# A change to a kernel

A Trainium2 kernel in Tile. Each change is traced through the code before it is run; then its result is given, and at the end why.

## The kernel

This version passes the check below. Parts that the changes do not touch are left out, as marked.

~~~python
import math
from contextlib import ExitStack
import concourse.bass as bass
import concourse.tile as tile
from concourse import bass_isa, mybir
from concourse.masks import make_identity
from concourse._compat import with_exitstack
F32 = mybir.dt.float32
BF16 = mybir.dt.bfloat16
FP8 = mybir.dt.float8e4
I32 = mybir.dt.int32
AF = mybir.ActivationFunctionType
ALU = mybir.AluOpType
AX = mybir.AxisListType
PSUM = bass.MemoryType.PSUM
P = 128
D = 256
S = 64
TG = 4
NTOK = TG * P
# ... lines 21 to 25 left out
class Linear:
# ... lines 27 to 31 left out
        self.bias = new([D], BF16, "l2_fb")
        dec.load(self.bias, dec.ins["l2_fb"].broadcast_to([P, D]))
        col = dec.small(1, "wmax", bufs=1)
        nc.vector.tensor_reduce(col, w, AX.XY, ALU.max, apply_absolute_value=True)
        self.ws, rws = self.all_max(col, "w")
        self.wq = new([2, D], FP8, "wq")
        nc.vector.tensor_scalar(self.wq, w, rws, None, ALU.mult, saturate=False)
# ... lines 39 to 57 left out
    def parts(self, g, pool, bank):
        nc, dec = self.nc, self.dec
        x, st = dec.X[g], {}
        def turn():
            st["ps"] = [dec.transpose4([x[:, t, c * P : (c + 1) * P] for t in range(TG)], "xt") for c in range(2)]
        def quantized():
            st["xq"] = pool.tile([P, 2, NTOK], FP8, tag="xq8", name="xq8", bufs=1)
            for c in range(2):
                nc.vector.tensor_scalar(st["xq"][:, c, :], st["ps"][c], self.rxs, None, ALU.mult, saturate=False)
        def tiles(t0):
            ps = bank("o8").rearrange("p (t d) -> p t d", t=2)
            for i in range(2):
                at = (t0 + i) * P
# ... lines 71 to 78 left out
        ends = dec.normalized_parts(x, x)
        return [turn, quantized, lambda: tiles(0), lambda: tiles(2), *ends]
class L1Ffn:
    EPS = 1e-8
    def __init__(self, dec, shared):
        self.dec, self.nc, self.shared, self.state = dec, dec.nc, shared, {}
        self.ident = shared.tile([P, P], BF16, tag="ident", name="ident")
        self.nc.vector.tensor_copy(self.ident, dec.ident)
    def load(self):
        dec, names = self.dec, ("l1_wg", "l1_wu", "l1_wd")
        self.raw = [dec.weight(name) for name in names]
        both = dec.ring.tile([P, 2, WCOLS], BF16, tag="w", name="l1_signs")
        self.out = [both[:, 0], both[:, 1], self.raw[2]]
        self.signs = []
        for w, out, name in zip(self.raw, self.out, names):
            n = dec.ins[name].shape[1]
            dec.load(w.rearrange("p (c n) -> p c n", n=n), dec.ins[name].rearrange("(c p) n -> p c n", p=P))
            self.signs.append(out.rearrange("p (c n) -> p c n", n=n))
# ... lines 97 to 108 left out
    def quantize(self, g, pool=None):
# ... lines 110 to 114 left out
        st = {}
# ... lines 116 to 136 left out
    def turn(self, g, banks, row_banks, pool=None):
        nc, dec, pool = self.nc, self.dec, pool or self.shared
        xq, am = self.state[g]
        flat = lambda ps: ps if len(ps.shape) == 2 else ps.rearrange("p i n -> p (i n)")
        ps = flat(banks).bitcast(BF16).rearrange("p (c n) -> p c n", c=2)
        for c in range(2):
            for t in range(TG):
                nc.tensor.transpose(ps[:, c, t * P : (t + 1) * P], xq[:, t, c * P : (c + 1) * P], self.ident)
        xt = pool.tile([P, 2, NTOK], BF16, tag="xt", name="xt")
        nc.scalar.copy(xt, ps)
        ps = flat(row_banks)
        for t in range(TG):
            nc.tensor.matmul(
                ps[:, t * P : (t + 1) * P], am[:, t : t + 1].broadcast_to([P, P]), dec.ident, start=True, stop=True
            )
        rows = pool.tile([P, NTOK], F32, tag="rows", name="rows")
        nc.scalar.copy(rows, ps)
        self.state[g] = xt, rows, am
class Decoder:
    def __init__(self, ctx, tc, ins, out):
        self.ctx, self.tc, self.nc = ctx, tc, tc.nc
        self.ins, self.out = ins, out
        self.n_groups = ins["x"].shape[0] // NTOK
        self.turn = 0
    def pool(self, ctx, name, bufs=2, **kw):
        return ctx.enter_context(self.tc.tile_pool(name=name, bufs=bufs, **kw))
    def copy(self, out, in_):
        self.turn ^= 1
        if self.turn:
            self.nc.scalar.copy(out, in_)
        else:
            self.nc.vector.tensor_copy(out, in_)
    def bank(self, name, tag="mm", bufs=4):
        return self.psum.tile([P, 512], F32, tag=tag, name=name, bufs=bufs)
    def small(self, n, tag, bufs=6):
        return self.smallp.tile([P, n], F32, tag=tag, name=tag, bufs=bufs)
    def rsqrt(self, out, in_, scale, eps):
        nc = self.nc
        nc.vector.tensor_scalar(out, in_, scale, eps, ALU.mult, ALU.add)
        n = out.shape[-1]
        nc.gpsimd.tensor_tensor(out, out, self.neg_half[:, :n], ALU.pow)
    def transpose4(self, in_blocks, name):
        ps = self.bank(name, tag="tr", bufs=2)
# ... lines 180 to 182 left out
    def transposed(self, src, pool, tag, bufs=None):
        xt = pool.tile([P, 2, NTOK], F32, tag=tag, name=tag, bufs=bufs)
# ... lines 185 to 188 left out
    def mean_rstd(self, src, n_tiles, eps):
        nc = self.nc
        n = src.shape[-1]
        parts = (n + 511) // 512
        st = self.smallp.tile([P, n_tiles, 6 * parts], F32, tag="bnst", name="bnst", bufs=4)
        mv = self.smallp.tile([P, n_tiles, 2], F32, tag="bnmv", name="bnmv", bufs=4)
# ... lines 195 to 200 left out
        rstd = self.small(n_tiles, "rstd", bufs=4)
        self.rsqrt(rstd, mv[:, :, 1], 1.0, eps)
        return mv, rstd
    def layernorm(self, out, z, eps=1e-5):
        mv, rstd = self.mean_rstd(z, TG, eps)
# ... lines 206 to 212 left out
    def normalized_parts(self, out, z):
        nc, st = self.nc, {}
        def statistics():
            mv, rstd = self.mean_rstd(z, TG, 1e-5)
            st["mv"], st["rstd"] = mv, rstd
        def apply():
            nb = self.small(TG, "nmr", bufs=4)
            rstd = st["rstd"]
            nc.vector.scalar_tensor_tensor(nb, st["mv"][:, :, 0], -1.0, rstd, ALU.mult, ALU.mult)
            for t in range(TG):
                nc.scalar.activation(
                    out[:, t, :], z[:, t, :], AF.Identity, bias=nb[:, t : t + 1], scale=rstd[:, t : t + 1]
                )
        return [statistics, apply]
    def softmax_rows(self, p, scores, n, scale, sums):
        nc = self.nc
        nb = self.small(n, "nb", bufs=8)
        nc.vector.tensor_reduce(nb, scores, AX.X, ALU.max, negate=True)
        if scale != 1.0:
            nc.vector.tensor_scalar_mul(nb, nb, scale)
        for i in range(n):
            nc.scalar.activation(
# ... lines 235 to 237 left out
                bias=nb[:, i : i + 1],
                scale=scale,
                accum_out=sums[:, i : i + 1],
            )
    def pipeline(self, items, stages):
        state = {}
# ... lines 244 to 250 left out
    def weight(self, name, dtype=F32):
        return self.ring.tile([P, WCOLS], dtype, tag="w", name=name)
    def load(self, out, in_):
        self.nc.sync.dma_start(out=out, in_=in_)
# ... lines 255 to 266 left out
    def add_row(self, ps, row, start=False, stop=True):
        self.nc.tensor.matmul(ps, self.ones_row, row, start=start, stop=stop)
    def run(self, layers):
        tc, nc, ctx = self.tc, self.nc, self.ctx
        self.const = self.pool(ctx, "const", 1)
        self.smallp = self.pool(ctx, "small", 4)
        self.xpool = self.pool(ctx, "xpool", 1)
        self.ring = self.pool(ctx, "ring", 8)
        self.X, self.CT, self.l3_rows = [], [], []
        for g in range(self.n_groups):
            xg = self.xpool.tile([P, TG, D], F32, tag=f"x{g}", name=f"x{g}")
            self.load(xg, self.ins["x"][g * NTOK : (g + 1) * NTOK, :].rearrange("(t p) d -> p t d", p=P))
            self.X.append(xg)
# ... lines 280 to 282 left out
        for g in range(self.n_groups):
            ct = self.xpool.tile([P, 2, NTOK], F32, tag=f"ct{g}", name=f"ct{g}")
            self.load(
                ct, self.ins["ctxT"][:, g * NTOK : (g + 1) * NTOK].rearrange("(c p) n -> p c n", p=P)
            )
            self.CT.append(ct)
# ... lines 289 to 292 left out
        for n in layers:
            with ExitStack() as lctx:
                self.psum = self.pool(lctx, f"psum{n}", 2, space=PSUM, reuse_waits="tile")
                steps[n](lctx)
        for g in range(self.n_groups):
            for t in range(TG):
                at = g * NTOK + t * P
                nc.sync.dma_start(out=self.out[at : at + P, :], in_=self.X[g][:, t, :])
    def constants(self):
# ... lines 302 to 314 left out
        self.same = new(P, "same")
        nc.gpsimd.memset(self.same, NEG)
        for b in range(2):
            nc.gpsimd.memset(self.same[b * S : (b + 1) * S, b * S : (b + 1) * S], 0.0)
# ... lines 319 to 323 left out
        for b in range(2):
            nc.gpsimd.memset(self.tri[b * S : (b + 1) * S, b * S : (b + 1) * S], 1.0)
        keep(self.tri, [[1, P]], 0, -1, 0.0)
        self.causal64 = new(S, "causal64")
        nc.gpsimd.memset(self.causal64, 0.0)
        for b in range(2):
            keep(self.causal64[b * S : (b + 1) * S, :], [[-1, S]], 0, 1, NEG)
        self.in16 = new(8, "in16")
        nc.gpsimd.memset(self.in16, 1.0)
        keep(self.in16, [[-16, 8]], 0, 1, 0.0)
        keep(self.in16, [[16, 8]], 15, -1, 0.0)
        self.in8 = new(4, "in8")
        nc.gpsimd.memset(self.in8, 1.0)
        for r in range(4):
# ... lines 338 to 343 stand in the diff
        self.l0w = [
            w[:, a : a + n].rearrange("p (c n) -> p c n", c=2)
            for a, n in ((0, 256), (256, 32), (288, 512), (800, 512))
        ]
        for t, name in zip(self.l0w, ("l0_kw", "l0_vw", "l0_qw", "l0_ow")):
            self.load(t, ins[name].rearrange("(c p) n -> p c n", p=P))
        self.l0b = self.column("l0_kb"), self.column("l0_qb", 2), self.spread(self.const, "l0_vb", 16)
    def l0_attn(self, ctx):
        nc, ins = self.nc, self.ins
        wk8, wv, wq, wo = self.l0w
        kb, qb, vb = self.l0b
        wk = ctx.enter_context(self.tc.tile_pool(name="l0a", bufs=2, reuse_waits="tile"))
# ... lines 356 to 358 left out
        mask = wk.tile([P, 4, S], BF16, tag="mask", name="mask", bufs=1)
        nc.vector.tensor_copy(mask, self.causal64.unsqueeze(1).broadcast_to([P, 4, S]))
        pair, kbp = (wk.tile([P, 2], F32, tag=n, name=n, bufs=1) for n in ("pair", "kbp"))
        in16 = self.in16.rearrange("p (r i) -> p i r", i=2)
        nc.vector.tensor_reduce(pair, in16, AX.X, ALU.add)
        nc.vector.tensor_scalar(kbp, pair, kb, None, ALU.mult)
        half = lambda b: slice(b * S, (b + 1) * S)
        rows = lambda r: slice(32 * r, 32 * r + 32)
        wide = lambda a: a.unsqueeze(2).broadcast_to([P, 16, S])
        groups, state = {}, {}
        def prepare(g):
            xt = wk.tile([P, 2, NTOK], F32, tag="xt", name="xt", bufs=1)
# ... lines 371 to 373 left out
            xb = wk.tile([P, TG, D], F32, tag="xb", name="xb", bufs=2)
            z = wk.tile([P, TG, D], F32, tag="z", name="z", bufs=2)
            groups[g] = qT, kbd, vbd, xb, z
            def turn():
                for c in range(2):
                    ps = self.transpose4([self.X[g][:, t, c * P : (c + 1) * P] for t in range(TG)], "xt")
                    nc.scalar.copy(xt[:, c, :], ps)
# ... lines 381 to 385 left out
            def keys_values():
                ps = projected(lambda c: wk8[:, c, :])
                for i in range(2):
                    nc.scalar.activation(
                        kbd[:, i, :], ps, AF.Identity, bias=kbp[:, i : i + 1], scale=pair[:, i : i + 1]
# ... lines 391 to 401 left out
                nc.vector.tensor_tensor(v, psv, vb.unsqueeze(1).broadcast_to([P, TG, 16]), ALU.add)
                for b in range(2):
                    nc.sync.dma_start(out=vs[half(b)], in_=v[half(1 - b)])
                groups[g, "v"] = v, vs
            def queries(h):
                if h == 0:
                    nc.gpsimd.tensor_tensor(xb, self.X[g], ob.unsqueeze(1).broadcast_to([P, TG, D]), ALU.add)
                else:
                    v, vs = groups.pop((g, "v"))
                    for h2 in range(2):
                        for b in range(2):
                            nc.gpsimd.tensor_copy(
                                vbd[half(h2), :, b, 16 * h2 : 16 * h2 + 16], (v if b == h2 else vs)[half(h2)]
                            )
                ps = projected(lambda c: wq[:, c, h * P : (h + 1) * P])
                nc.scalar.activation(qT[:, h, :], ps, AF.Identity, bias=qb[:, h : h + 1])
            return [turn, keys_values, lambda: queries(0), lambda: queries(1)]
        def scores(g, t):
            qT, kbd = groups[g][:2]
            ps = self.psum.tile([P, 4, 512], F32, tag="s", name="s", bufs=1)[:, :, : 4 * S]
            for r in range(4):
                nc.tensor.matmul(ps[:, r, :], ident, mask.rearrange("p h k -> p (h k)"), start=True, stop=False)
            for h in range(2):
                for b in range(2):
                    at = t * P + b * S
                    for r in range(4):
                        nc.tensor.matmul(
                            ps[half(b), r, h * P : (h + 1) * P].rearrange("p (i k) -> p i k", i=2),
                            qT[rows(r), h, at : at + S], kbd[rows(r), :, at : at + S],
                            start=False, stop=h == 1,
                        )
            s4 = ps.rearrange("p r (i k) -> p r i k", k=S)
            s = wk.tile([P, 4, 4, S], F32, tag="s", name="s", bufs=4)
            mx = self.small(16, "mx16")
            mx4 = mx.rearrange("p (r i) -> p r i", r=4)
            nc.vector.tensor_reduce(mx4, s4, AX.X, ALU.max)
            nc.vector.tensor_tensor(s, s4, mx4.unsqueeze(3).broadcast_to([P, 4, 4, S]), ALU.subtract)
            return s
        def exponentials(s):
            nc.scalar.activation(s, s, AF.Exp, scale=0.25)
        def probabilities(s):
            s3 = s.rearrange("p r i k -> p (r i) k")
            sm = self.small(16, "sm16")
            nc.vector.tensor_reduce(sm, s3, AX.X, ALU.add)
            nc.vector.reciprocal(sm, sm)
            nc.gpsimd.tensor_tensor(s3, s3, wide(sm), ALU.mult)
        def turned(s):
            pts = []
            for h in range(2):
                ps = self.transpose4(
                    [s[:, r, 2 * h : 2 * h + 2, :].rearrange("p i k -> p (i k)") for r in range(4)], "pt"
                )
                pt = wk.tile([P, 4, P], F32, tag="pt", name="pt", bufs=4)
                nc.scalar.copy(pt.rearrange("p j q -> p (j q)"), ps)
                pts.append(pt)
            return pts
        def values(g, t, pts):
            vbd = groups[g][2]
            pso = self.bank("ot", tag="ot", bufs=1)
            for h in range(2):
                for b in range(2):
                    for j in range(4):
                        nc.tensor.matmul(
                            pso[32 * j : 32 * j + 32, h * P + b * S : h * P + (b + 1) * S],
                            vbd[:, t, b, :], pts[h][:, j, half(b)], start=True, stop=True,
                        )
            ot = wk.tile([P, 2, P], F32, tag="ot", name="ot")
            nc.scalar.copy(ot.rearrange("p h q -> p (h q)"), pso[:, : 2 * P])
            return ot
        def output(g, t, ot):
            ps = self.bank("o", tag="acc", bufs=1)
            for h in range(2):
                nc.tensor.matmul(ps[:, :D], ot[:, h, :], wo[:, h, :], start=h == 0, stop=h == 1)
# ... lines 475 to 530 stand in the diff
        if g % 2 == 0:
            self.cn = self.weight("cn").rearrange("p (g t d) -> p g t d", g=2, t=TG)
        cn = self.cn[:, g % 2]
        self.load(cn, self.ins["ctx"][g * NTOK : (g + 1) * NTOK, :].rearrange("(t p) d -> p t d", p=P))
        return cn
    def l0_both(self, ctx):
        nc, ins = self.nc, self.ins
# ... lines 538 to 546 stand in the diff
            ("l0_wu", "l0_su", HID, 2),
            ("l0_wd", "l0_sd", D, HC),
        ):
            sc = self.spread(wk, sc_name, n)
            raw = self.weight(name, I32)
            full = ins[name].shape[0] // P
            r3 = raw[:, : parts * n].rearrange("p (c n) -> p c n", c=parts)
            w3 = raw.bitcast(F32)[:, : parts * n].rearrange("p (c n) -> p c n", c=parts)
            self.load(r3[:, :full, :], ins[name][: full * P, :].rearrange("(c p) n -> p c n", p=P))
            blocks = [(slice(0, P), c) for c in range(full)]
            if full < parts:
                rest = slice(0, ins[name].shape[0] - full * P)
                self.load(r3[rest, full, :], ins[name][full * P :, :])
                blocks.append((rest, full))
            for rows, c in blocks:
                nc.vector.scalar_tensor_tensor(
                    w3[rows, c, :], r3[rows, c, :], -128.0, sc[rows], ALU.add, ALU.mult
                )
# ... lines 565 to 638 stand in the diff
            n = min(P, HID - h0)
            pg, pu = self.bank("gate", tag="gu", bufs=3), self.bank("up", tag="gu", bufs=3)
            for ps, w in ((pg, wg), (pu, wu)):
                for c in range(2):
                    nc.tensor.matmul(ps[:n], w[:, c, h0 : h0 + n], xt[:, c, :], start=c == 0, stop=c == 1)
            h = wk.tile([P, NTOK], F32, tag="hid", name="hid", bufs=4)
            nc.scalar.activation(h[:n], pg[:n], AF.Silu)
            nc.vector.tensor_tensor(h[:n], h[:n], pu[:n], ALU.mult)
            state[g, "h", i] = h, n
        def down(g, i):
            h, n = state.pop((g, "h", i))
            if i == 0:
                state[g, "acc"] = [
                    self.psum.tile([P, 2, D], F32, tag="acc", name="acc", bufs=2) for _ in range(2)
                ]
            for t in range(TG):
                nc.tensor.matmul(
                    state[g, "acc"][t // 2][:, t % 2, :], h[:n, t * P : (t + 1) * P], wd[:n, i, :],
                    start=i == 0 and t % 2 == 0, stop=i == HC - 1, skip_group_check=True,
                )
            if i < HC - 1:
                return
# ... lines 661 to 674 stand in the diff
                if behind:
                    behind()
                if u - 1 in at:
# ... lines 678 to 713 stand in the diff
        nc.vector.tensor_copy(ident, self.ident)
        mask = wk.tile([P, TG, P], BF16, tag="mask", name="mask", bufs=1)
        nc.vector.tensor_copy(mask, self.same.unsqueeze(1).broadcast_to([P, TG, P]))
        flat = lambda a: a.rearrange("p t n -> p (t n)")
        state = {}
        def ring(name):
            return self.bank(name, tag="tr", bufs=3)
        def rows_turned(g):
            xt = wk.tile([P, 2, NTOK], F32, tag="xt", name="xt")
            for c, copy in enumerate((nc.scalar.copy, nc.vector.tensor_copy)):
# ... lines 724 to 726 left out
                copy(xt[:, c, :], ps)
            xb = wk.tile([P, TG, D], F32, tag="xb", name="xb", bufs=3)
            nc.gpsimd.tensor_tensor(xb, self.X[g], bo.unsqueeze(1).broadcast_to([P, TG, D]), ALU.add)
            state[g] = xt, xb
        def keys_values(g):
            xt, xb = state[g]
            out = []
            for name, w_, b_ in (("kT", wkk, bk), ("vT", wvv, bv)):
# ... lines 735 to 738 left out
                nc.scalar.activation(t_, ps, AF.Identity, bias=b_)
                out.append(t_)
            state[g] = *out, xb
        def scores(g):
            kT, vT, xb = state[g]
            ps = self.bank("s", tag="s", bufs=1)
            for t in range(TG):
                cols = slice(t * P, (t + 1) * P)
                nc.tensor.matmul(
                    ps[:, cols], vT[:, cols], kT[:, cols], start=t == 0, stop=False, skip_group_check=True
                )
            nc.tensor.matmul(ps, ident, flat(mask), start=False, stop=True, skip_group_check=True)
            s, sm = wk.tile([P, TG, P], F32, tag="s", name="s"), self.small(TG, "sm4")
            self.softmax_rows(s, ps.rearrange("p (t i) -> p t i", t=TG), TG, 1.0 / DH, sm)
            nc.vector.reciprocal(sm, sm)
            ps = ring("v")
            for t in range(TG):
                nc.tensor.transpose(ps[:, t * P : (t + 1) * P], vT[:, t * P : (t + 1) * P], self.ident)
            v = wk.tile([P, TG, DH], F32, tag="v", name="v")
            nc.scalar.copy(flat(v), ps)
            state[g] = s, sm, v, xb
        def turned(g):
            ps = ring("pt")
            for t in range(TG):
                nc.tensor.transpose(ps[:, t * P : (t + 1) * P], state[g][0][:, t, :], self.ident)
            pt = wk.tile([P, TG, P], F32, tag="pt", name="pt")
            nc.vector.tensor_copy(flat(pt), ps)
            return pt
        def values(g, pt):
            v, ps = state[g][2], ring("ot")
            for t in range(TG):
                nc.tensor.matmul(ps[:, t * P : (t + 1) * P], v[:, t, :], pt[:, t, :], start=True, stop=True)
            ot = wk.tile([P, NTOK], F32, tag="ot", name="ot")
            nc.scalar.copy(ot, ps)
            return ot
        def output(g, ot):
            _, sm, _, xb = state.pop(g)
            z = wk.tile([P, TG, D], F32, tag="z", name="z")
            for t in range(TG):
                if t % 2 == 0:
                    ps = self.psum.tile([P, 2, D], F32, tag="acc", name="o", bufs=2)
                nc.tensor.matmul(ps[:, t % 2, :], ot[:, t * P : (t + 1) * P], wo, start=True, stop=True)
# ... lines 781 to 785 left out
        with self.tc.manual_schedule(engines={mybir.EngineType.PE}):
            for i in range(n + 2):
                if i < n:
                    rows_turned(i)
                if i >= 2:
                    pt = turned(i - 2)
# ... lines 792 to 797 left out
    def l1_both(self, ctx):
        shared = self.pool(ctx, "l1b", 1)
        later, first = [], L1Ffn(self, shared)
        for body in (self.l1_xattn, self.l1_ffn):
            with ExitStack() as part:
                self.psum = self.pool(part, "psum_" + body.__name__, 2, space=PSUM, reuse_waits="tile")
                body(part, shared, later, first)
    def l1_xattn(self, ctx, shared, later, first):
        nc, ins = self.nc, self.ins
        wk = self.pool(ctx, "l1x", 2)
        bank = lambda name: self.psum.tile([P, 2, D], F32, tag="b", name=name, bufs=8)
        gamma = self.spread(self.const, "l1_gamma", 1)
        scale = 1.0 / math.sqrt(8.0)
        NB = 4
        both = [self.weight(f"l1x{i}").rearrange("p (i j c) -> p i j c", i=2, j=4) for i in range(NB)]
        xr, cr = [w[:, 0] for w in both], [w[:, 1] for w in both]
        vt = [wk.tile([P, 2, 16, 32], F32, tag=f"vt{i}", name="vt", bufs=1) for i in range(2)]
# ... lines 815 to 831 left out
        state = {}
        def load(g, t):
            i = (g * TG + t) % NB
            if t == 0:
                nc.sync.dma_start(out=xd[g].rearrange("(t p) d -> p t d", p=P), in_=self.X[g])
            for r in range(4):
                rows = slice(t * P + 32 * r, t * P + 32 * r + 32)
                part = slice(32 * r, 32 * r + 8)
                self.load(
                    cr[i][part],
                    ins["ctx"][g * NTOK + rows.start : g * NTOK + rows.stop, :].rearrange("(j d) c -> d j c", d=8),
                )
                self.load(xr[i][part], xd[g][rows, :].rearrange("(j d) c -> d j c", d=8))
            self.load(xr[i][8:P:32].rearrange("r j q -> r (j q)"), none)
# ... lines 846 to 882 left out
        def values(g, t):
            v = vt[t % 2]
            src = self.CT[g][:, :, t * P : (t + 1) * P].rearrange("p c (h d) -> p c h d", d=8)
            for c in range(2):
                nc.gpsimd.tensor_copy(v[:, c, :, :8], src[:, c])
# ... lines 888 to 900 left out
        def store(i):
# ... lines 902 to 911 left out
            if t == TG - 1:
                sm = shared.tile([NH, D], F32, tag="sm", name="sm", bufs=2)
# ... lines 914 to 918 left out
        NH = 16 * TG
# ... lines 920 to 934 left out
        def normalized(g):
            z = state.pop((g, "z"))
            mv, rstd = self.mean_rstd(z, TG, 1e-5)
# ... lines 938 to 941 left out
        tiles = [(g, t) for g in range(self.n_groups) for t in range(TG)]
# ... lines 943 to 946 left out
        before, turn, wait, units = None, None, 0, 0
        first.load()
        ahead = first.weights() + first.quantize(0) + [lambda: first.turn(0, bank("xt"), bank("rows"))]
        with self.tc.manual_schedule(engines=engines):
            for step in range(n + 2):
# ... lines 952 to 970 left out
                turn = new
# ... lines 972 to 974 left out
    def quantized_rows(self, out, src, n_tiles, n, eps, work, levels):
        nc = self.nc
        mv, rstd = self.mean_rstd(src, n_tiles, eps)
# ... lines 978 to 982 left out
        nc.vector.tensor_reduce(am, work, AX.X, ALU.max, apply_absolute_value=True)
# ... lines 984 to 986 left out
        for t in range(n_tiles):
            w, st, rt = work[:, t, :], s[:, t : t + 1], am[:, t : t + 1]
# ... lines 989 to 995 left out
    def l1_ffn(self, ctx, shared, later, first):
        nc = self.nc
        HC = 8
        wk = ctx.enter_context(self.tc.tile_pool(name="l1f", bufs=2, reuse_waits="tile"))
        wg, wu, wd = first.signs
        state = first.state
# ... lines 1002 to 1012 left out
        def down(g, i):
            h = state.pop((g, i))
            if i == 0:
                state[g, "acc"] = [
                    self.psum.tile([P, 2, D], F32, tag="acc", name="acc", bufs=2) for _ in range(2)
# ... lines 1018 to 1032 left out
        with self.tc.manual_schedule(engines={mybir.EngineType.PE}):
            units = [(g, i) for g in range(self.n_groups) for i in range(HC)]
            parts, wait = [], 0
# ... lines 1036 to 1053 left out
    def l2_l3(self, ctx):
        shared = self.pool(ctx, "l2s", 1)
        linear = Linear(self, shared)
        for body in (self.l2_mix, self.l3_attn):
            with ExitStack() as part:
                self.psum = self.pool(part, "psum_" + body.__name__, 2, space=PSUM, reuse_waits="tile")
                body(part, linear)
    def l2_mix(self, ctx, linear):
        nc, ins = self.nc, self.ins
        EPS, HC, NB = 1.1920929e-07, 8, NTOK // S
        wk = self.pool(ctx, "l2m", 2)
# ... lines 1065 to 1080 left out
        state = {}
        def bank(name):
            return self.bank(name, tag="a", bufs=3)
        def turned(src, out, c):
            ps = bank("tr")
            for t in range(TG):
                nc.tensor.transpose(ps[:, t * P : (t + 1) * P], src[:, t, c * P : (c + 1) * P], self.ident)
            nc.scalar.copy(out, ps)
# ... lines 1089 to 1097 left out
            xt = wk.tile([P, 2, NTOK], F32, tag="xt", name="xt")
# ... lines 1099 to 1154 left out
                    self.psum.tile([P, 2, D], F32, tag="acc", name="acc", bufs=2) for _ in range(2)
# ... lines 1156 to 1199 left out
                def sums(c=c, e=e, ev=ev, pq=pq):
                    nc.vector.tensor_tensor(
                        ev, e[:, 2:4, :], v[:, c, :].unsqueeze(1).broadcast_to([P, 2, NTOK]), ALU.mult
                    )
                    nc.gpsimd.memset(pq[:, :, 0:1], 0.0)
                    for i, add in enumerate((ev[:, 1, :], e[:, 3, :])):
                        nc.vector.tensor_tensor_scan(pq[:, i, 1:], e[:, 1, :], add, 0.0, ALU.mult, ALU.add)
# ... lines 1207 to 1212 left out
                def divided(c=c, pq=pq):
                    nc.vector.reciprocal(pq[:, 1, :NTOK], pq[:, 1, :NTOK])
                    nc.vector.tensor_tensor(y[:, c, :], pq[:, 0, :NTOK], pq[:, 1, :NTOK], ALU.mult)
# ... lines 1216 to 1271 left out
    def heads_transposed(self, wk, src, tag, scale=None, bufs=2):
        ps = self.transpose4([src[:, h, :] for h in range(4)], tag)
# ... lines 1274 to 1281 left out
    def project(self, ps, lhs, w, cols, bias=None):
# ... lines 1283 to 1288 left out
        ps = self.bank("s")
# ... lines 1290 to 1296 left out
        sm = self.small(4, "smh")
# ... lines 1298 to 1302 left out
        pt = self.heads_transposed(wk, s, "pt")
        ps = self.bank("pv")
# ... lines 1305 to 1335 left out
        half = lambda b: slice(b * S, (b + 1) * S)
# ... lines 1337 to 1342 left out
        bias = pool.tile([P, 16, S], F32, tag="bias", name="bias", bufs=1)
# ... lines 1344 to 1349 left out
    def l3_attn(self, ctx, linear):
        nc = self.nc
        EPS = 1e-5
        wk = ctx.enter_context(self.tc.tile_pool(name="l3a", bufs=2, reuse_waits="tile"))
        wq, wkk, wp, wv = (self.big_weight(n) for n in ("l3a_wq", "l3a_wk", "l3a_wproj", "l3a_wv"))
# ... lines 1355 to 1357 left out
        half = lambda b: slice(b * S, (b + 1) * S)
        wide = lambda a, n: a.unsqueeze(2).broadcast_to([P, a.shape[1], n])
        steps = [(g, t, hb) for g in range(self.n_groups) for t in range(TG) for hb in range(2)]
        xts, zs, state, accs = {}, {}, {}, {}
# ... lines 1362 to 1395 left out
        def turn(i, u):
            qT = self.heads_transposed(wk, state.pop((i, "q", u)), "qT", bufs=3)
            kT = self.heads_transposed(wk, state.pop((i, "k", u)), "kT", both, bufs=3)
            state[i, "T", u] = qT, kT
# ... lines 1400 to 1419 left out
        def turned(i):
            s = state[i, "s"][0]
            ps = self.transpose4([s[:, 2 * j : 2 * j + 2, :].rearrange("p h k -> p (h k)") for j in range(4)], "pt")
            pt = wk.tile([P, 4, P], F32, tag="pt", name="pt")
            self.copy(pt.rearrange("p j q -> p (j q)"), ps)
            state[i, "pt"] = pt
# ... lines 1426 to 1524 left out
    def l3_xattn(self, ctx):
        nc, ins = self.nc, self.ins
        EPS = 1e-6
        wk = self.pool(ctx, "l3x", 2)
# ... lines 1529 to 1532 left out
        wo = self.big_weight("l3x_wo")
# ... lines 1534 to 1543 left out
        half = lambda b: slice(b * S, (b + 1) * S)
        steps = [(g, t, hb) for g in range(self.n_groups) for t in range(TG) for hb in range(2)]
        xts, zs, tiles, state = {}, {}, {}, {}
# ... lines 1547 to 1602 left out
        def turned(s):
            ps = self.transpose4([s[:, 2 * j : 2 * j + 2, :].rearrange("p h k -> p (h k)") for j in range(4)], "pt")
            pt = wk.tile([P, 4, P], F32, tag="pt", name="pt")
            self.copy(pt.rearrange("p j q -> p (j q)"), ps)
            return pt
        def values(g, t, hb, pt):
            _, v, vs = tiles[g, t]
            pss = [self.bank("y", tag="y", bufs=2) for _ in range(2)]
            for u in range(2):
                for b in range(2):
                    for h2 in range(2):
                        out = pss[h2].rearrange("p (u j b q) -> p u j b q", u=2, j=2, b=2)
                        nc.tensor.matmul(
                            out[:, u, :, b, :], (v if b == h2 else vs)[half(h2), 2 * hb + u, :],
                            pt[half(h2), 2 * u : 2 * u + 2, half(b)], start=True, stop=True,
                        )
            yts = []
            for h2 in range(2):
                yt = wk.tile([P, 4, P], F32, tag="yt", name="yt", bufs=4)
                self.copy(yt.rearrange("p j q -> p (j q)"), pss[h2])
                yts.append(yt)
            return yts
        def output(g, t, hb, yts):
            if hb == 0:
                tiles[g, t, "acc"] = self.bank("acc", tag="acc", bufs=1)
            acc = tiles[g, t, "acc"]
# ... lines 1629 to 1672 left out
        nc, ins = self.nc, self.ins
# ... lines 1674 to 1677 left out
        nc.vector.tensor_reduce(col, w, AX.X, ALU.add, apply_absolute_value=True)
# ... lines 1679 to 1690 left out
        nc, st = self.nc, {}
# ... lines 1692 to 1710 left out
        half = (n + 1) // 2
# ... lines 1712 to 1722 left out
        wk = self.pool(ctx, "l3f", 2)
        groups, state = {}, {}
        def turn(g):
            xt = wk.tile([P, 2, NTOK], F32, tag="xt", name="xt")
            for c in range(2):
                ps = self.transpose4([self.l3_rows[g][:, t, c * P : (c + 1) * P] for t in range(TG)], "xt")
                nc.scalar.copy(xt[:, c, :], ps)
            groups[g] = xt
# ... lines 1731 to 1745 left out
        def turned(h):
            ht = wk.tile([P, 8, P], F32, tag="ht", name="ht")
            for i in range(2):
                ps = self.transpose4([h[:, 0, (4 * i + j) * P : (4 * i + j + 1) * P] for j in range(4)], "ht")
                nc.scalar.copy(ht[:, 4 * i : 4 * i + 4, :].rearrange("p j t -> p (j t)"), ps)
            return ht
# ... lines 1752 to 1760 left out
        tiles = [(g, t) for g in range(self.n_groups) for t in range(TG)]
# ... lines 1762 to 1854 left out
    arrays, ins = {}, {}
# ... lines 1856 to 1858 left out
        ins[name] = nc.dram_tensor(f"in_{name}", a.shape, mybir.dt.from_np(a.dtype), kind="ExternalInput").ap()
# ... lines 1860 to 1864 left out
~~~

## The check

Each version is built for the chip and then run in the instruction-level simulator with its race detector on. The run must end, and the outputs must be finite and agree with the reference within bounds. A version can fail by a data race, a semaphore race, a deadlock, NaN or inf, wrong values, a read of memory that it has not written, or a refusal by the build. The simulator fills memory that was never written with NaN and refuses most reads of bytes that still belong to an earlier tile. Tile gives a tile its slot at its first write; tiles of one tag take their slots in the order in which the code first writes them, while other ready work may be reordered; a deadlock over slots is found when the kernel is built.

## Change 1, to the kernel above

~~~diff
--- before.py
+++ after.py
@@ -338,6 +338,74 @@
             rows = self.in8[r * 32 : (r + 1) * 32, :]
             keep(rows, [[-8, 4]], 0, 1, 0.0)
             keep(rows, [[8, 4]], 7, -1, 0.0)
+    def tile_sum(self, state, g, t, z, a, b):
+        nc = self.nc
+        if t == 0:
+            state[g, "mv"] = self.smallp.tile([P, TG, 2], F32, tag="bnmv", name="bnmv", bufs=4)
+        st = self.smallp.tile([P, 6], F32, tag="bnst1", name="bnst1", bufs=4)
+        nc.vector.tensor_tensor(z[:, t, :], a, b, ALU.add)
+        nc.vector.bn_stats(st, z[:, t, :])
+        nc.vector.bn_aggr(state[g, "mv"][:, t, :], st)
+    def group_end(self, state, g, x, z, parts=1):
+        nc, mv = self.nc, state.pop((g, "mv"))
+        rstd, nb = self.small(TG, "rstd", bufs=4), self.small(TG, "nmr", bufs=4)
+        self.rsqrt(rstd, mv[:, :, 1], 1.0, 1e-5)
+        def apply(ts):
+            if ts[0] == 0:
+                nc.vector.scalar_tensor_tensor(nb, mv[:, :, 0], -1.0, rstd, ALU.mult, ALU.mult)
+            for i in ts:
+                nc.scalar.activation(
+                    x[:, i, :], z[:, i, :], AF.Identity, bias=nb[:, i : i + 1], scale=rstd[:, i : i + 1]
+                )
+        n = TG // parts
+        return [lambda i=i: apply(range(i * n, i * n + n)) for i in range(parts)]
+    def channel_attention(self, state, p_tile, vt_tile, z_tile, s_banks, o_bank):
+        nc = self.nc
+        half = lambda b: slice(b * S, (b + 1) * S)
+        scale = 1.0 / 16.0
+        def scores(g, t):
+            x, cn = self.X[g], self.cns[g]
+            if t == 0:
+                state[g, "z"] = z_tile()
+            ps = s_banks()
+            for e in range(2):
+                for b in range(2):
+                    nc.tensor.matmul(
+                        ps[:, b, e, :], cn[half(b), t, e * P : (e + 1) * P], x[half(b), t, :], start=True, stop=True
+                    )
+            nb, sm = self.small(4, "nb4"), self.small(4, "sm4x")
+            nc.vector.tensor_reduce(nb, ps, AX.X, ALU.max, negate=True)
+            nc.vector.tensor_scalar_mul(nb, nb, scale)
+            p = p_tile()
+            for b in range(2):
+                for e in range(2):
+                    i = 2 * b + e
+                    nc.scalar.activation(
+                        p[:, b, e, :], ps[:, b, e, :], AF.Exp, bias=nb[:, i : i + 1], scale=scale,
+                        accum_out=sm[:, i : i + 1],
+                    )
+            state[g, t] = p, sm
+        def divided(g, t):
+            p, sm = state[g, t]
+            nc.vector.reciprocal(sm, sm)
+            vt = vt_tile()
+            src = self.CT[g][:, :, t * P : (t + 1) * P].rearrange("p e (b s) -> p b e s", b=2)
+            sums = sm.rearrange("p (b e) -> p b e", b=2)
+            for b in range(2):
+                nc.gpsimd.tensor_tensor(
+                    vt[:, b], src[:, b], sums[:, b].unsqueeze(2).broadcast_to([P, 2, S]), ALU.mult
+                )
+            state[g, t] = p, vt
+        def values(g, t):
+            p, vt = state.pop((g, t))
+            ps = o_bank()
+            for e in range(2):
+                for b in range(2):
+                    nc.tensor.matmul(ps[half(b), :D], vt[:, b, e, :], p[:, b, e, :], start=e == 0, stop=e == 1)
+            z = state[g, "z"]
+            self.tile_sum(state, g, t, z, ps[:, :D], self.X[g][:, t, :])
+            return self.group_end(state, g, self.X[g], state.pop((g, "z"))) if t == TG - 1 else []
+        return scores, divided, values
     def l0_weights(self):
         ins = self.ins
         w = self.weight("l0a")
@@ -475,56 +543,58 @@
             return ps
         def ended(g, t, ps):
             xb, z = groups[g][3:]
-            if t == 0:
-                groups[g, "mv"] = self.smallp.tile([P, TG, 2], F32, tag="bnmv", name="bnmv", bufs=4)
-            mv = groups[g, "mv"]
-            st = self.smallp.tile([P, 6], F32, tag="bnst1", name="bnst1", bufs=4)
-            nc.vector.tensor_tensor(z[:, t, :], ps[:, :D], xb[:, t, :], ALU.add)
-            nc.vector.bn_stats(st, z[:, t, :])
-            nc.vector.bn_aggr(mv[:, t, :], st)
-            if t < TG - 1:
-                return
-            rstd, nb = self.small(TG, "rstd", bufs=4), self.small(TG, "nmr", bufs=4)
-            self.rsqrt(rstd, mv[:, :, 1], 1.0, 1e-5)
-            def shifts():
-                nc.vector.scalar_tensor_tensor(nb, mv[:, :, 0], -1.0, rstd, ALU.mult, ALU.mult)
-            def apply(t0):
-                for i in (t0, t0 + 1):
-                    nc.scalar.activation(
-                        self.X[g][:, i, :], z[:, i, :], AF.Identity, bias=nb[:, i : i + 1], scale=rstd[:, i : i + 1]
-                    )
-            ends.extend([shifts, lambda: apply(0), lambda: apply(2)])
+            self.tile_sum(groups, g, t, z, ps[:, :D], xb[:, t, :])
+            if t == TG - 1:
+                ends.extend(self.group_end(groups, g, self.X[g], z, 2))
         ends = []
         tiles = [(g, t) for g in range(self.n_groups) for t in range(TG)]
         n = len(tiles)
+        four = lambda a: a.rearrange("p r i k -> p (r i k)").rearrange("p (b e d) -> p b e d", b=2, e=2)
+        self.cns = [self.context(g) for g in range(self.n_groups)]
+        next_scores, next_divided, next_values = self.channel_attention(
+            {},
+            lambda: four(wk.tile([P, 4, 4, S], F32, tag="s", name="s", bufs=4)),
+            lambda: wk.tile([P, 4, P], F32, tag="pt", name="pt", bufs=4)[:, :2].rearrange("p b (e s) -> p b e s", e=2),
+            lambda: wk.tile([P, TG, D], F32, tag="z", name="z", bufs=2),
+            lambda: self.psum.tile([P, 4, 512], F32, tag="s", name="s", bufs=1)[:, :2].rearrange(
+                "p b (e d) -> p b e d", e=2
+            ),
+            lambda: self.bank("o", tag="ot", bufs=1),
+        )
         E = mybir.EngineType
         with self.tc.manual_schedule(engines={E.PE, E.Activation, E.DVE, E.Pool}):
             for part in prepare(0):
                 part()
             parts = []
-            for i in range(n + 4):
+            for i in range(n + TG + 2):
                 behind = ends.pop(0) if ends else None
-                if i >= 4:
+                if 4 <= i <= n + 3:
                     ended(*tiles[i - 4], state.pop((i - 4, "ps")))
                 if i < n:
                     g, t = tiles[i]
                     if t == 0 and g + 1 < self.n_groups:
                         parts = prepare(g + 1)
                     state[i, "s"] = scores(g, t)
+                elif i < n + TG:
+                    next_scores(0, i - n)
                 if 1 <= i <= n:
                     probabilities(state[i - 1, "s"])
+                elif n < i <= n + TG:
+                    next_divided(0, i - n - 1)
                 if 3 <= i <= n + 2:
                     state[i - 3, "o"] = values(*tiles[i - 3], state.pop((i - 3, "pt")))
+                if 2 <= i <= n + 1:
+                    state[i - 2, "pt"] = turned(state.pop((i - 2, "s")))
                 if parts:
                     parts.pop(0)()
                 if i < n:
                     exponentials(state[i, "s"])
-                if 2 <= i <= n + 1:
-                    state[i - 2, "pt"] = turned(state.pop((i - 2, "s")))
                 if behind:
                     behind()
                 if 3 <= i <= n + 2:
                     state[i - 3, "ps"] = output(*tiles[i - 3], state.pop((i - 3, "o")))
+                if i >= n + 2:
+                    ends.extend(next_values(0, i - n - 2))
             for part in ends:
                 part()
     def context(self, g):
@@ -538,9 +608,6 @@
         HID = 704
         HC = (HID + P - 1) // P
         wk = ctx.enter_context(self.tc.tile_pool(name="l0b", bufs=2, reuse_waits="tile"))
-        cns = [self.context(g) for g in range(self.n_groups)]
-        half = lambda b: slice(b * S, (b + 1) * S)
-        scale = 1.0 / 16.0
         ws = []
         for name, sc_name, n, parts in (
             ("l0_wg", "l0_sg", HID, 2),
@@ -565,74 +632,21 @@
             ws.append(w3)
         wg, wu, wd = ws
         state, ends = {}, []
-        def ended(g, z):
-            mv = state.pop((g, "mv"))
-            rstd, nb = self.small(TG, "rstd", bufs=4), self.small(TG, "nmr", bufs=4)
-            self.rsqrt(rstd, mv[:, :, 1], 1.0, 1e-5)
-            def apply():
-                nc.vector.scalar_tensor_tensor(nb, mv[:, :, 0], -1.0, rstd, ALU.mult, ALU.mult)
-                for i in range(TG):
-                    nc.scalar.activation(
-                        self.X[g][:, i, :], z[:, i, :], AF.Identity, bias=nb[:, i : i + 1], scale=rstd[:, i : i + 1]
-                    )
-            ends.append(apply)
-        def sums(g, t, z, ps):
-            if t == 0:
-                state[g, "mv"] = self.smallp.tile([P, TG, 2], F32, tag="bnmv", name="bnmv", bufs=4)
-            st = self.smallp.tile([P, 6], F32, tag="bnst1", name="bnst1", bufs=4)
-            nc.vector.tensor_tensor(z[:, t, :], ps, self.X[g][:, t, :], ALU.add)
-            nc.vector.bn_stats(st, z[:, t, :])
-            nc.vector.bn_aggr(state[g, "mv"][:, t, :], st)
-        def scores(g, t):
-            x, cn = self.X[g], cns[g]
-            if t == 0:
-                state[g, "z"] = wk.tile([P, TG, D], F32, tag="z", name="z", bufs=3)
-            ps = self.psum.tile([P, 2, 2, D], F32, tag="s", name="s", bufs=1)
-            for e in range(2):
-                for b in range(2):
-                    nc.tensor.matmul(
-                        ps[:, b, e, :], cn[half(b), t, e * P : (e + 1) * P], x[half(b), t, :], start=True, stop=True
-                    )
-            nb, sm = self.small(4, "nb4"), self.small(4, "sm4x")
-            nc.vector.tensor_reduce(nb, ps, AX.X, ALU.max, negate=True)
-            nc.vector.tensor_scalar_mul(nb, nb, scale)
-            p = wk.tile([P, 2, 2, D], F32, tag="p", name="p", bufs=3)
-            for b in range(2):
-                for e in range(2):
-                    i = 2 * b + e
-                    nc.scalar.activation(
-                        p[:, b, e, :], ps[:, b, e, :], AF.Exp, bias=nb[:, i : i + 1], scale=scale,
-                        accum_out=sm[:, i : i + 1],
-                    )
-            state[g, t] = p, sm
-        def divided(g, t):
-            p, sm = state[g, t]
-            nc.vector.reciprocal(sm, sm)
-            vt = wk.tile([P, 2, 2, S], F32, tag="vt", name="vt", bufs=3)
-            src = self.CT[g][:, :, t * P : (t + 1) * P].rearrange("p e (b s) -> p b e s", b=2)
-            sums_ = sm.rearrange("p (b e) -> p b e", b=2)
-            for b in range(2):
-                nc.gpsimd.tensor_tensor(
-                    vt[:, b], src[:, b], sums_[:, b].unsqueeze(2).broadcast_to([P, 2, S]), ALU.mult
-                )
-            state[g, t] = p, vt
-        def values(g, t):
-            p, vt = state.pop((g, t))
-            ps = self.bank("o", tag="o", bufs=1)
-            for e in range(2):
-                for b in range(2):
-                    nc.tensor.matmul(ps[half(b), :D], vt[:, b, e, :], p[:, b, e, :], start=e == 0, stop=e == 1)
-            z = state[g, "z"]
-            sums(g, t, z, ps[:, :D])
-            if t == TG - 1:
-                ended(g, state.pop((g, "z")))
+        scores, divided, values = self.channel_attention(
+            state,
+            lambda: wk.tile([P, 2, 2, D], F32, tag="p", name="p", bufs=3),
+            lambda: wk.tile([P, 2, 2, S], F32, tag="vt", name="vt", bufs=3),
+            lambda: wk.tile([P, TG, D], F32, tag="z", name="z", bufs=3),
+            lambda: self.psum.tile([P, 2, 2, D], F32, tag="s", name="s", bufs=1),
+            lambda: self.bank("o", tag="o", bufs=1),
+        )
         def turn(g):
             xt = wk.tile([P, 2, NTOK], F32, tag="xt", name="xt")
-            for c, copy in enumerate((nc.scalar.copy, nc.vector.tensor_copy)):
+            for c in range(2):
                 ps = self.bank("xt", tag="gu", bufs=3)
                 for t in range(TG):
                     nc.tensor.transpose(ps[:, t * P : (t + 1) * P], self.X[g][:, t, c * P : (c + 1) * P], self.ident)
-                copy(xt[:, c, :], ps)
+                nc.vector.tensor_copy(xt[:, c, :], ps)
             state[g, "xt"] = xt
         def hidden(g, i):
             xt, h0 = state[g, "xt"], i * P
@@ -661,14 +675,15 @@
             acc = state.pop((g, "acc"))
             z = wk.tile([P, TG, D], F32, tag="z", name="z", bufs=3)
             for t in range(TG):
-                sums(g, t, z, acc[t // 2][:, t % 2, :])
-            ended(g, z)
-        tiles = [(g, t) for g in range(self.n_groups) for t in range(TG)]
+                self.tile_sum(state, (g, 1), t, z, acc[t // 2][:, t % 2, :], self.X[g][:, t, :])
+            ends.extend(self.group_end(state, (g, 1), self.X[g], z))
         units = [(g, i) for g in range(self.n_groups) for i in range(HC)]
-        at = {HC * (g - 1) + t - 2: (g, t) for g, t in tiles}
+        at = {HC * (g - 1) + t - (1 if g == 1 else 2): (g, t) for g in range(1, self.n_groups) for t in range(TG)}
+        self.l1_weights()
         E = mybir.EngineType
         with self.tc.manual_schedule(engines={E.PE, E.Activation, E.DVE, E.Pool}):
-            for u in range(min(at), len(units) + 2):
+            turn(0)
+            for u in range(-1, len(units) + 2):
                 behind = ends.pop(0) if ends else None
                 if 0 <= u < len(units):
                     hidden(*units[u])
@@ -678,36 +693,42 @@
                     divided(*at[u - 1])
                 if u in at:
                     scores(*at[u])
+                if u >= 0 and (u + 1) % HC == 0 and (u + 1) // HC < self.n_groups:
+                    turn((u + 1) // HC)
                 if u >= 2:
                     down(*units[u - 2])
                 if u - 2 in at:
-                    values(*at[u - 2])
-                if (u + 1) % HC == 0 and (u + 1) // HC < self.n_groups:
-                    turn((u + 1) // HC)
+                    ends.extend(values(*at[u - 2]))
+                if u in (HC * 6, HC * 6 + 3):
+                    self.l1_output_weight(u == HC * 6)
             for part in ends:
                 part()
+    def l1_weights(self):
+        ins, DH = self.ins, 128
+        w = self.weight("l1a")
+        wkk = w[:, 0:256].rearrange("p (c n) -> p c n", c=2)
+        wvv = w[:, 256:512].rearrange("p (c n) -> p c n", c=2)
+        self.load(wkk, ins["l1_wk"].rearrange("(c p) n -> p c n", p=P))
+        self.load(wvv, ins["l1_wv"].rearrange("(c p) n -> p c n", p=P))
+        raw = []
+        for i in range(2):
+            r = self.weight(f"l1_wo{i}").rearrange("p (h n) -> p h n", h=8)
+            self.load(r, ins["l1_wo"][i * 8 * DH : (i + 1) * 8 * DH, :].rearrange("(h p) n -> p h n", p=P))
+            raw.append(r.rearrange("p h n -> p n h"))
+        self.l1w = wkk, wvv, w[:, 512:768], w[:, 768:1024], raw
+    def l1_output_weight(self, first):
+        nc = self.nc
+        wo, half, raw = self.l1w[2:]
+        if first:
+            nc.vector.tensor_reduce(wo, raw[0], AX.X, ALU.add)
+        else:
+            nc.vector.tensor_reduce(half, raw[1], AX.X, ALU.add)
+            nc.vector.tensor_tensor(wo, wo, half, ALU.add)
     def l1_attn(self, ctx):
         nc, ins = self.nc, self.ins
         DH = 128
         wk = self.pool(ctx, "l1a", 2)
-        w = self.weight("l1a")
-        wkk = w[:, 0:256].rearrange("p (c n) -> p c n", c=2)
-        wvv = w[:, 256:512].rearrange("p (c n) -> p c n", c=2)
-        wo = w[:, 512:768]
-        self.load(wkk, ins["l1_wk"].rearrange("(c p) n -> p c n", p=P))
-        self.load(wvv, ins["l1_wv"].rearrange("(c p) n -> p c n", p=P))
-        raw = []
-        for i in range(2):
-            r = self.weight(f"l1_wo{i}")
-            self.load(
-                r.rearrange("p (h n) -> p h n", h=8),
-                ins["l1_wo"][i * 8 * DH : (i + 1) * 8 * DH, :].rearrange("(h p) n -> p h n", p=P),
-            )
-            raw.append(r)
-        half = w[:, 768:1024]
-        nc.vector.tensor_reduce(wo, raw[0].rearrange("p (h n) -> p n h", h=8), AX.X, ALU.add)
-        nc.vector.tensor_reduce(half, raw[1].rearrange("p (h n) -> p n h", h=8), AX.X, ALU.add)
-        nc.vector.tensor_tensor(wo, wo, half, ALU.add)
+        wkk, wvv, wo = self.l1w[:3]
         bk, bv = self.column("l1_bk"), self.column("l1_bv_col")
         bo = self.spread(self.const, "l1_bo", D)
         ident = wk.tile([P, P], BF16, tag="ident", name="ident", bufs=1)
~~~

### Trace

1. Hunks in order.
- Adds `tile_sum`, `group_end` and `channel_attention`: small tags bnmv, bnst1, rstd, nmr, nb4, sm4x; buffers come from passed lambdas.
- `l0_attn`: `ended` uses the helpers. `self.cns` is loaded here. Attention for group 0 of `l0_both` is appended on tags s, pt, z and PSUM s, ot. The loop runs to `n + TG + 2`; `turned` moves ahead of `exponentials`.
- `l0_both`: local helpers go, both `turn` copies are on DVE, FFN statistics use key `(g, 1)`, `at` covers g >= 1, `turn(0)` precedes the loop, and `turn` precedes `down`.
- `l1_weights` and `l1_output_weight` move the l1 loads and reductions into `l0_both`; `l1_attn` reads `self.l1w`.

2. Helpers, keys. `tile_sum` writes `state[g, "mv"]` at t == 0 and `group_end` pops `(g, "mv")`. With g = `(g, 1)` both use `((g, 1), "mv")`. Could it meet `state[g, t]` at t = 1? That key is `(g, 1)`, not a pair holding it. The `ts[0] == 0` branch writes `nb` before any activation reads it, since the first lambda is range(0, 2) or range(0, 4), and `ends` is popped from the front.

3. Shapes in the appended attention. PSUM: `[P, 4, 512]` cut to `[:, :2]`, then `(e d)` with e=2, gives `[P, 2, 2, 256]`, so b selects a bank. The score matmuls contract over `cn[half(b), ...]`, rows 0-63 or 64-127, two different row tiles. The Trainium skill's PSUM page warns that different row tiles may not write one bank at the same time. Here b=0 and b=1 write different banks. `p`: 4*4*64 = 1024 elements as 2x2x256. `vt`: `[P, 4, 128][:, :2]` becomes `[P, 2, 2, 64]`, Pool writes `vt[:, b]` from SBUF operands only. Values write `ps[half(b), :D]` with K=128: column halves, with start on e == 0 for each half's own quadrants. Legal.

4. Trips of the `l0_attn` loop, with n = 4 * n_groups.
 i=4: `ended` of tile 0, whose "ps" was stored at i=3.
 i=n: `next_scores(0,0)`, `probabilities(n-1)`, `values(n-3)`, `turned(n-2)`.
 i=n+2: `values(n-1)`, its copy to `ot`, output, then `next_values(0,0)`.
 i=n+3: last `ended`. i=n+5: `next_values(0,3)`, whose end is flushed after the loop.
 `state` is popped only where stored.

5. Does tag s (4 slots) jam under the manual order? At i=n the first write of p0 finds s(n-1) and s(n-2) alive: three. At n+1: s(n-1), p0, p1. At n+2: p0, p1, p2, and p0 ends with `next_values(0,0)`. Never more than four.

6. Tag pt (4 slots). First writes: T(n-2) twice at i=n; vt0 at n+1, with T(n-3) read by `values` at i=n; then T(n-1) twice at n+1, after `values(n-2)` in the same trip released T(n-2). vt1 at n+2 finds vt0 and the T(n-1) pair alive: four in all. vt2 at n+3 follows `values(n-1)` and `next_values(0,0)`. It fits exactly, each release ahead of the claim.

7. Tag z (2 slots), claimed at first write. The last group's z is first written at i=n, and the new z at n+2. The second-last group's `group_end` comes at i=n-1, giving two parts popped at n and n+1. Its z is finished before n+2. But at i=n the z before that must also be gone: the second-last z was first written at n-4, and the third-last one's parts ran at n-4 and n-3. Closed.

8. PSUM in `l0_attn`. Bank ot has one buffer: at n+2 `nc.scalar.copy` of `pso` precedes the `next_values` matmuls. At later trips the DVE sum precedes the next claim. Bank s: the DVE and, in the appended trips, Exp reads of trip i come before the scores of i+1. Moving `turned` up only places its tr claims before those of `parts`, each followed at once by a copy where printed. The body of `projected` is left out, but its position relative to `output` and `values` is unchanged.

9. Data of the early group 0. Its X[0] was normalized after group 0's tiles, i = 8 and 9. `next_values` adds `self.X[g]`, and the X[0] rewrite runs in the flush, after the last read. CT[0] and `self.cns[0]` are loaded by DMA, and `context` runs before any read.

10. `l0_both` order. HC = 6. `at`: g=1 gives u = -1..2; g=2 gives 4..7; in general 6(g-1)+t-2. Is X[1] ready for `turn(1)` at u=5? `values(1,3)` comes at u=4, its single end is popped at u=5, and `behind()` stands before `turn`. For g=2: values at 9, apply at 10, turn at 11. FFN ends arrive at 6k+7 and are popped at 6k+8, so no queue builds up ahead of an attention end. `turn(0)` reads X[0] after the l0 flush; the `u >= 0` guard stops a second one at u=-1.

11. Slots of `l0_both`. p holds u, u-1, u-2: three of three. xt: `turn(g+1)` follows the last `hidden` of group g, two of two. gu: `hidden` claims two banks, consumed by Silu and the multiply before `turn` claims more. PSUM sum: s 2, o 1, gu 3, acc 2 = 8.

12. Ring order is still cn tiles, three FFN weights, l1a, l1_wo0, l1_wo1. Can the early l1 loads block? With eight groups: l0a, four cn, three weights fill eight slots. l1a takes the finished l0a slot; wo0 waits for the cn of groups 0-1 (last `scores(1,3)`, u=2); wo1 for groups 2-3 (u=13). The printed `l0_both` loop issues no DMA behind them that its work needs, so the sync queue may stand. The reductions come at 36 and 39, later than both releases.

13. Is `wo` always written? `if u in (HC * 6, HC * 6 + 3)` means u = 36 and 39, while the loop ends at 6 * n_groups + 1. Seven or more groups are required; with six or fewer, `wo` is never complete. `n_groups` comes from `ins["x"].shape[0]`, which is not printed. Nothing printed shows fewer than seven. This remains an open condition.

14. `self.l1w[:3]` gives wkk, wvv, wo; `self.l1w[2:]` gives wo, half, raw: five entries, consistent. `raw` is the same "p n h" view as before, reduced over h. The wo and half columns 512-1024 are disjoint from the loaded 0-512.

15. Weighing. Slot counts, bank use, keys and order close. The riskiest new access is the early use of tags pt and z by group 0's attention, closed by `values` standing before `turned` and by the two end parts popped at n and n+1. The one residual is the group count behind `HC * 6`. The version is expected to pass.

Verdict before the run: it passes the check (chance of passing: 84 in 100).

### Result

The version passed the check. It also gave the right result on a Trainium2 chip.

## Why change 1 passed

A near version deadlocked:

~~~text
DeadlockException: Deadlock detected!
Tile o_2951 (needed by I-2952, InstMatmult from kernel.py::404) is waiting for a slot of tag 'acc' of pool 'psum0' (bufs=1); all of that tag's slots are held by o_2948.
Tile l1_wo0_3067 (needed by I-3068, InstDMACopy from kernel.py::254) is waiting for a slot of tag 'w' of pool 'ring' (bufs=8); all of that tag's slots are held by cn_171, cn_174, cn_177, cn_180, l0_wd_3055, l0_wg_3043, l0_wu_3049, l1a_3064.
If the tiles on a line above must be live at the same time, raise bufs= for their tag or give some of them another tag.
  line 1882, in kernel: with tile.TileContext(nc) as tc:
~~~

From that version to this one:

~~~diff
--- before.py
+++ after.py
@@ -560,5 +560,5 @@
                 "p b (e d) -> p b e d", e=2
             ),
-            lambda: self.bank("o", tag="acc", bufs=1),
+            lambda: self.bank("o", tag="ot", bufs=1),
         )
         E = mybir.EngineType
~~~

The tightest place is trip i = n + 2. There `output` fills the single `acc` bank for the last tile and keeps it in `state[i - 3, "ps"]`. Its only reader, the DVE add in `ended`, comes one trip later. In the same trip, after `output`, `next_values(0, 0)` claims its own bank.

The passing line `lambda: self.bank("o", tag="ot", bufs=1)` takes the `ot` bank. `values` has already emptied it earlier in that trip with `nc.scalar.copy(ot.rearrange("p h q -> p (h q)"), pso[:, : 2 * P])`. Later claims follow the `tile_sum` add that reads the previous one.

The near version said `tag="acc"`. Its message says `o_2951` waits for tag `acc`, held by `o_2948`; likely these are the banks of `next_values(0, 0)` and of the last `output`. The matmul waits for the add in `ended`. Under `manual_schedule`, that add stands on DVE behind the `tile_sum` add that needs the matmul: a cycle. The message and the code's order give this rule.

The ring line about `l1_wo0_3067` is likely a consequence: it waits for a `cn` tile whose readers come later. The passing version has the same ring order and completes.

The trace in hindsight. The forecast was right. Step 8 decided it: `nc.scalar.copy` of `pso` precedes the `next_values` matmuls, and later sums precede the next claim. Step 4 had the order of trip n + 2. The closing step ranked tags pt and z as riskiest, while the near version broke on the bank; the trace never set `ot` against `acc`. The doubt in step 13 closes: four `cn` tiles of two groups each mean seven or eight groups, so u = 36 and 39 both occur before the loop ends, and the pass agrees. Steps 8 and 12 left unprinted bodies and other DMA aside, which the pass supports.

To carry over. When work is appended to a manually ordered software pipeline and borrows a one-buffer PSUM tag, check that the tag's previous tile has its last reader earlier in program order than the new claim, not in the next trip.
